# A change to a kernel

A Trainium2 kernel in raw Bass. Each change is traced through the code before it is run; then its result is given, and at the end why.

## The kernel

This version passes the check below.

~~~python
from contextlib import ExitStack
import concourse.bass as bass
from concourse import mybir
F32 = mybir.dt.float32
I32 = mybir.dt.int32
U32 = mybir.dt.uint32
ALU = mybir.AluOpType
ACT = mybir.ActivationFunctionType
P = 128
def dlrm_tower(nc, dense, ids, tables, w1z, w1d, b1, w2, b2, w3, out):
    B, D = dense.shape
    NT = len(tables)
    NF = NT + 1
    T = B // P
    J, Q = 4, P // 4
    S, MM = 4, (NF + 3) // 4
    H1, H2 = w2.shape
    C1, C2 = H1 // P, H2 // P
    GF = 4
    groups = [list(range(g, min(g + GF, NF))) for g in range(0, NF, GF)]
    NG = len(groups)
    QB = Q // 2
    with ExitStack() as ctx:
        def sb(name, shape, dt=F32):
            return ctx.enter_context(nc.sbuf_tensor(name, shape, dt))
        def psum(name, shape):
            return ctx.enter_context(nc.psum_tensor(name, shape, F32))
        def sem(name):
            return ctx.enter_context(nc.semaphore(name))
        ids_sb = sb("ids_sb", [P, T, NT], I32)
        rows = sb("rows", [P, T, NF, D])
        feat = sb("feat", [P, B, NF])
        zt = sb("zt", [P, 2, MM, P])
        ident = sb("ident", [P, P])
        w1z_sb = sb("w1z_sb", [P, MM, H1])
        w1d_sb = sb("w1d_sb", [P, H1])
        b1_sb = sb("b1_sb", [P, C1])
        w2_sb = sb("w2_sb", [P, C1, H2])
        b2_sb = sb("b2_sb", [P, C2])
        w3_sb = sb("w3_sb", [P, C2])
        dT = sb("dT", [P, B])
        h1 = sb("h1", [P, C1, P])
        h2 = sb("h2", [P, C2, P])
        y_sb = sb("y_sb", [1, B])
        ps_t = psum("ps_t", [P, 2, 4 * P])
        ps_g = psum("ps_g", [P, 2, 512])
        ps_h1 = psum("ps_h1", [P, C1, P])
        ps_h2 = psum("ps_h2", [P, 512])
        ids_in = sem("ids_in")
        dense_in = sem("dense_in")
        w1_in = sem("w1_in")
        w2_in = sem("w2_in")
        gathered = [[sem(f"gathered_{t}_{g}") for g in range(NG)] for t in range(T)]
        ident_zeroed = sem("ident_zeroed")
        zt_zeroed = sem("zt_zeroed")
        ident_ready = sem("ident_ready")
        transposed = sem("transposed")
        evacuated = sem("evacuated")
        grams = sem("grams")
        z_taken = [sem(f"z_taken_{half}") for half in range(2)]
        l1_done = sem("l1_done")
        h1_ready = sem("h1_ready")
        l2_done = sem("l2_done")
        h2_ready = sem("h2_ready")
        l3_done = sem("l3_done")
        y_ready = sem("y_ready")
        out_done = sem("out_done")
        block = ctx.enter_context(nc.Block())
        @block.sync
        def _(sp):
            sp.dma_start(ids_sb[:], ids.rearrange("(t p) n -> p t n", p=P)).then_inc(ids_in, 16)
            sp.dma_start(rows[:, :, 0, :], dense.rearrange("(t p) d -> p t d", p=P)).then_inc(dense_in, 16)
            sp.dma_start(w1z_sb[:], w1z).then_inc(w1_in, 16)
            sp.dma_start(w1d_sb[:], w1d).then_inc(w1_in, 16)
            sp.dma_start(b1_sb[:], b1).then_inc(w1_in, 16)
            sp.dma_start(w2_sb[:], w2.rearrange("(c p) h -> p c h", p=P)).then_inc(w2_in, 16)
            sp.dma_start(b2_sb[:], b2).then_inc(w2_in, 16)
            sp.dma_start(w3_sb[:], w3).then_inc(w2_in, 16)
            sp.wait_ge(y_ready, T)
            sp.dma_start(out.rearrange("b o -> o b"), y_sb[:]).then_inc(out_done, 16)
            sp.wait_ge(out_done, 16)
        @block.gpsimd
        def _(pool):
            pool.wait_ge(ids_in, 16)
            for t in range(T):
                for g, fs in enumerate(groups):
                    for f in fs:
                        if f > 0:
                            pool.indirect_dma_start(
                                out=rows[:, t, f, :], out_offset=None, in_=tables[f - 1],
                                in_offset=bass.IndirectOffsetOnAxis(ap=ids_sb[:, t, f - 1:f].bitcast(U32), axis=0),
                            ).then_inc(gathered[t][g], 16)
                    if t == 0 and g == 0:
                        pool.memset(ident[:], 0.0).then_inc(ident_zeroed, 1)
                        pool.wait_ge(ident_zeroed, 1)
                        pool.affine_select(out=ident[:], in_=ident[:], compare_op=ALU.not_equal, fill=1.0, base=0,
                                           pattern=[[-1, P]], channel_multiplier=1).then_inc(ident_ready, 1)
        @block.tensor
        def _(pe):
            pe.wait_ge(ident_ready, 1)
            pe.wait_ge(dense_in, 16)
            def transposes(t):
                for g, fs in enumerate(groups):
                    n = t * NG + g
                    pe.wait_ge(gathered[t][g], 16 * len([f for f in fs if f > 0]))
                    if n >= 2:
                        pe.wait_ge(evacuated, n - 1)
                    for i, f in enumerate(fs):
                        last = pe.transpose(ps_t[:, n % 2, i * P:(i + 1) * P], rows[:, t, f, :], ident[:])
                    last.then_inc(transposed, 1)
            def gram(t):
                pe.wait_ge(evacuated, (t + 1) * NG)
                for half in range(2):
                    if t > 0:
                        pe.wait_ge(z_taken[half], t)
                    for q in range(QB):
                        for j in range(J):
                            b = t * P + 32 * j + half * QB + q
                            last = pe.matmul(ps_g[32 * j:32 * j + NF, half, q * NF:(q + 1) * NF],
                                             feat[:, b, :], feat[:, b, :], start=True, stop=True)
                    last.then_inc(grams, 1)
            def tower(t):
                if t == 0:
                    pe.wait_ge(w1_in, 48)
                else:
                    pe.wait_ge(h1_ready, t)
                for half in range(2):
                    pe.wait_ge(z_taken[half], t + 1)
                for c in range(C1):
                    for mm in range(MM):
                        pe.matmul(ps_h1[:, c, :], w1z_sb[:, mm, c * P:(c + 1) * P], zt[:, t % 2, mm, :],
                                  start=(mm == 0), stop=False)
                    last = pe.matmul(ps_h1[:, c, :], w1d_sb[:, c * P:(c + 1) * P], feat[:, t * P:(t + 1) * P, 0],
                                     start=False, stop=True)
                last.then_inc(l1_done, 1)
                if t == 0:
                    pe.wait_ge(w2_in, 48)
                pe.wait_ge(h1_ready, t + 1)
                if t > 0:
                    pe.wait_ge(y_ready, t)
                for c2 in range(C2):
                    for c in range(C1):
                        last = pe.matmul(ps_h2[:, c2 * P:(c2 + 1) * P], w2_sb[:, c, c2 * P:(c2 + 1) * P], h1[:, c, :],
                                         start=(c == 0), stop=(c == C1 - 1))
                last.then_inc(l2_done, 1)
                pe.wait_ge(h2_ready, t + 1)
                for c2 in range(C2):
                    last = pe.matmul(ps_h2[0:1, C2 * P:(C2 + 1) * P], w3_sb[:, c2:c2 + 1], h2[:, c2, :],
                                     start=(c2 == 0), stop=(c2 == C2 - 1))
                last.then_inc(l3_done, 1)
            for t in range(T):
                transposes(t)
                gram(t)
                tower(t)
        def z_copy(copy, t, half):
            for s in range(S):
                k = len(range(s, NF, 4))
                for j in range(J):
                    src = ps_g[32 * j:32 * j + NF, half, 0:QB * NF].rearrange("p (q m) -> p m q", m=NF)[:, s:NF:4, :]
                    b0 = 32 * j + half * QB
                    dst = zt[32 * s:32 * s + NF, t % 2, 0:k, b0:b0 + QB]
                    last = copy(dst, src)
            last.then_inc(z_taken[half], 1)
        @block.vector
        def _(dve):
            dve.memset(zt[:], 0.0).then_inc(zt_zeroed, 1)
            dve.wait_ge(zt_zeroed, 1)
            for t in range(T):
                for g, fs in enumerate(groups):
                    n = t * NG + g
                    dve.wait_ge(transposed, n + 1)
                    dve.tensor_copy(feat[:, t * P:(t + 1) * P, fs[0]:fs[-1] + 1].rearrange("p b f -> p f b"),
                                    ps_t[:, n % 2, 0:len(fs) * P].rearrange("p (f b) -> p f b", b=P),
                                    ).then_inc(evacuated, 1)
                if t >= 2:
                    dve.wait_ge(l1_done, t - 1)
                dve.wait_ge(grams, 2 * t + 1)
                z_copy(dve.tensor_copy, t, 0)
        @block.scalar
        def _(act):
            act.wait_ge(zt_zeroed, 1)
            for t in range(T):
                if t >= 2:
                    act.wait_ge(l1_done, t - 1)
                act.wait_ge(grams, 2 * t + 2)
                z_copy(act.copy, t, 1)
                act.wait_ge(l1_done, t + 1)
                if t > 0:
                    act.wait_ge(l2_done, t)
                else:
                    act.wait_ge(w1_in, 48)
                for c in range(C1):
                    last = act.activation(h1[:, c, :], ps_h1[:, c, :], ACT.Relu, bias=b1_sb[:, c:c + 1])
                last.then_inc(h1_ready, 1)
                act.wait_ge(l2_done, t + 1)
                if t > 0:
                    act.wait_ge(l3_done, t)
                else:
                    act.wait_ge(w2_in, 48)
                for c2 in range(C2):
                    last = act.activation(h2[:, c2, :], ps_h2[:, c2 * P:(c2 + 1) * P], ACT.Relu, bias=b2_sb[:, c2:c2 + 1])
                last.then_inc(h2_ready, 1)
                act.wait_ge(l3_done, t + 1)
                act.copy(y_sb[:, t * P:(t + 1) * P], ps_h2[0:1, C2 * P:(C2 + 1) * P]).then_inc(y_ready, 1)
def kernel(**inputs):
    import numpy as np
    import concourse.bacc as bacc
    from concourse import mybir as mb
    from concourse.bass_utils import run_bass_kernel_spmd
    names = [f"tbl_{i}" for i in range(sum(n.startswith("tbl_") for n in inputs))]
    nf = len(names) + 1
    w1 = np.asarray(inputs["W_top1"])
    h1 = w1.shape[1]
    n0, m0 = np.triu_indices(nf, k=1)
    w1z = np.zeros((128, (nf + 3) // 4, h1), w1.dtype)
    w1z[32 * (m0 % 4) + n0, m0 // 4] = w1[:len(n0)]
    arrays = {
        "dense": inputs["r_dense"], "ids": inputs["ids"],
        **{n: inputs[n] for n in names},
        "w1z": w1z, "w1d": w1[len(n0):], "b1": np.asarray(inputs["b_top1"]).reshape(-1, 128).T,
        "w2": inputs["W_top2"], "b2": np.asarray(inputs["b_top2"]).reshape(-1, 128).T,
        "w3": np.asarray(inputs["W_top3"]).reshape(-1, 128).T,
    }
    arrays = {n: np.ascontiguousarray(a) for n, a in arrays.items()}
    nc = bacc.Bacc("TRN2", target_bir_lowering=False, num_devices=1)
    a = {n: nc.dram_tensor(n, x.shape, mb.dt.from_np(x.dtype), kind="ExternalInput").ap() for n, x in arrays.items()}
    out = nc.dram_tensor("out", (arrays["dense"].shape[0], 1), mb.dt.float32, kind="ExternalOutput").ap()
    dlrm_tower(nc, a["dense"], a["ids"], [a[n] for n in names], a["w1z"], a["w1d"], a["b1"], a["w2"], a["b2"], a["w3"], out)
    r = run_bass_kernel_spmd(nc, [arrays], core_ids=[0])
    return r.results[0]["out"]
~~~

## The check

Each version is built for the chip and then run in the instruction-level simulator with its race detector on. The run must end, and the outputs must be finite and agree with the reference within bounds. A version can fail by a data race, a semaphore race, a deadlock, NaN or inf, wrong values, a read of memory that it has not written, or a refusal by the build. The simulator fills memory that was never written with NaN and refuses most reads of bytes that still belong to an earlier tile.

## Change 1, to the kernel above

~~~diff
--- before.py
+++ after.py
@@ -2,24 +2,37 @@
 import concourse.bass as bass
 from concourse import mybir
 F32 = mybir.dt.float32
+F32R = mybir.dt.float32r
 I32 = mybir.dt.int32
 U32 = mybir.dt.uint32
 ALU = mybir.AluOpType
 ACT = mybir.ActivationFunctionType
 P = 128
-def dlrm_tower(nc, dense, ids, tables, w1z, w1d, b1, w2, b2, w3, out):
+QUAD = 4
+GROUP = 4
+def table_split(rows):
+    n = next(n for n in range(P, 0, -1) if rows % n == 0)
+    return n, rows // n
+def dlrm_tower(nc, dense, ids, ids_by_table, gathered_tables, picked_tables, table_of_slot,
+               w1z, w1d, w2, b2, w3, out):
     B, D = dense.shape
-    NT = len(tables)
-    NF = NT + 1
+    NG, NK = len(gathered_tables), len(picked_tables)
+    NF = 1 + NG + NK
+    NM = NF - 1
     T = B // P
-    J, Q = 4, P // 4
-    S, MM = 4, (NF + 3) // 4
+    TQ = P // QUAD
+    QROW = QUAD * NM
+    BANK_QUADS = 512 // QROW
+    GJOBS = TQ // BANK_QUADS
+    MM = (NM + 3) // 4
     H1, H2 = w2.shape
-    C1, C2 = H1 // P, H2 // P
-    GF = 4
-    groups = [list(range(g, min(g + GF, NF))) for g in range(0, NF, GF)]
-    NG = len(groups)
-    QB = Q // 2
+    C1 = H1 // P
+    slots = [list(range(g, min(g + GROUP, 1 + NG))) for g in range(0, 1 + NG, GROUP)]
+    TG = len(slots)
+    splits = [table_split(tb.shape[0]) for tb in picked_tables]
+    KP, CMAX = max(n for n, _ in splits), max(c for _, c in splits)
+    PAD = 32 - NF
+    TW = P * NF + PAD
     with ExitStack() as ctx:
         def sb(name, shape, dt=F32):
             return ctx.enter_context(nc.sbuf_tensor(name, shape, dt))
@@ -27,204 +40,349 @@
             return ctx.enter_context(nc.psum_tensor(name, shape, F32))
         def sem(name):
             return ctx.enter_context(nc.semaphore(name))
-        ids_sb = sb("ids_sb", [P, T, NT], I32)
-        rows = sb("rows", [P, T, NF, D])
-        feat = sb("feat", [P, B, NF])
-        zt = sb("zt", [P, 2, MM, P])
+        ids_sb = sb("ids_sb", [P, T, ids.shape[1]], I32)
+        ids_bc = sb("ids_bc", [P, NK, B], I32)
+        row_ids_int = sb("row_ids_int", [P, CMAX], I32)
+        row_ids = {c: sb(f"row_ids_{c}", [P, c]) for c in sorted({c for _, c in splits})}
+        table = sb("table", [P, 2, CMAX * D])
+        table_hi = sb("table_hi", [P, 2, CMAX * D], F32R)
+        table_lo = sb("table_lo", [P, 2, CMAX * D], F32R)
+        onehot = sb("onehot", [P, 2, CMAX, B], F32R)
+        rows = sb("rows", [P, 2, 1 + NG, D])
+        feat = sb("feat", [P, T, TW])
+        gram = sb("gram", [P, TQ, QROW])
+        zt = sb("zt", [P, MM, P])
         ident = sb("ident", [P, P])
         w1z_sb = sb("w1z_sb", [P, MM, H1])
         w1d_sb = sb("w1d_sb", [P, H1])
-        b1_sb = sb("b1_sb", [P, C1])
         w2_sb = sb("w2_sb", [P, C1, H2])
-        b2_sb = sb("b2_sb", [P, C2])
-        w3_sb = sb("w3_sb", [P, C2])
-        dT = sb("dT", [P, B])
-        h1 = sb("h1", [P, C1, P])
-        h2 = sb("h2", [P, C2, P])
-        y_sb = sb("y_sb", [1, B])
-        ps_t = psum("ps_t", [P, 2, 4 * P])
-        ps_g = psum("ps_g", [P, 2, 512])
-        ps_h1 = psum("ps_h1", [P, C1, P])
+        b2_sb = sb("b2_sb", [P, H2])
+        w3_sb = sb("w3_sb", [P, H2])
+        h1 = sb("h1", [P, H1])
+        h1t = sb("h1t", [P, C1, P])
+        h2 = sb("h2", [P, H2])
+        h2w = sb("h2w", [P, H2])
+        y = sb("y", [P, T])
+        ps_t = psum("ps_t", [P, 2, GROUP * P])
+        ps_g = psum("ps_g", [P, 3, 512])
+        ps_h1 = psum("ps_h1", [P, H1])
+        ps_h1t = psum("ps_h1t", [P, C1, P])
         ps_h2 = psum("ps_h2", [P, 512])
         ids_in = sem("ids_in")
-        dense_in = sem("dense_in")
+        ids_bc_in = sem("ids_bc_in")
+        dense_in = [sem(f"dense_in_{n}") for n in range(2)]
+        table_in = [sem(f"table_in_{n}") for n in range(2)]
         w1_in = sem("w1_in")
         w2_in = sem("w2_in")
-        gathered = [[sem(f"gathered_{t}_{g}") for g in range(NG)] for t in range(T)]
+        gathered = [[sem(f"gathered_{t}_{g}") for g in range(TG)] for t in range(T)]
         ident_zeroed = sem("ident_zeroed")
-        zt_zeroed = sem("zt_zeroed")
         ident_ready = sem("ident_ready")
+        pads_zeroed = sem("pads_zeroed")
+        zt_filled = sem("zt_filled")
+        ids_made = sem("ids_made")
+        row_ids_ready = sem("row_ids_ready")
+        hi_ready = sem("hi_ready")
+        lo_ready = sem("lo_ready")
+        onehot_ready = sem("onehot_ready")
+        picked = sem("picked")
+        picked_taken = sem("picked_taken")
         transposed = sem("transposed")
-        evacuated = sem("evacuated")
-        grams = sem("grams")
-        z_taken = [sem(f"z_taken_{half}") for half in range(2)]
+        transposed_taken = sem("transposed_taken")
+        products = sem("products")
+        products_taken = [sem(f"products_taken_{n}") for n in range(2)]
+        z_ready = [sem(f"z_ready_{n}") for n in range(2)]
         l1_done = sem("l1_done")
         h1_ready = sem("h1_ready")
+        h1_transposed = sem("h1_transposed")
+        h1t_ready = sem("h1t_ready")
         l2_done = sem("l2_done")
+        h2_sum = sem("h2_sum")
         h2_ready = sem("h2_ready")
-        l3_done = sem("l3_done")
         y_ready = sem("y_ready")
         out_done = sem("out_done")
         block = ctx.enter_context(nc.Block())
+        def features(t):
+            return feat[:, t, 0:P * NF].rearrange("p (b f) -> p b f", f=NF)
+        def steps(pick, turn, product, l1, l2):
+            for k in range(NK):
+                pick(k)
+            turn(0)
+            product(0)
+            for t in range(1, T):
+                turn(t)
+                l1(t - 1)
+                product(t)
+                l2(t - 1)
+            l1(T - 1)
+            l2(T - 1)
+        def nothing(_):
+            pass
         @block.sync
         def _(sp):
             sp.dma_start(ids_sb[:], ids.rearrange("(t p) n -> p t n", p=P)).then_inc(ids_in, 16)
-            sp.dma_start(rows[:, :, 0, :], dense.rearrange("(t p) d -> p t d", p=P)).then_inc(dense_in, 16)
+            def load_table(k):
+                n, c = splits[k]
+                if k >= 2:
+                    sp.wait_ge(hi_ready, k - 1)
+                    sp.wait_ge(lo_ready, k - 1)
+                src = picked_tables[k].rearrange("(p c) d -> p (c d)", c=c)
+                cut = n // 16 * 16
+                sp.dma_start(table[0:cut, k % 2, 0:c * D], src[0:cut, :]).then_inc(table_in[k % 2], 16)
+                if cut < n:
+                    sp.dma_start(table[cut:n, k % 2, 0:c * D], src[cut:n, :]).then_inc(table_in[k % 2], 16)
+            load_table(0)
+            sp.dma_start(ids_bc[:], ids_by_table.unsqueeze(0).to_broadcast([P, NK, B])).then_inc(ids_bc_in, 16)
+            load_table(1)
+            for t in range(2):
+                sp.dma_start(rows[:, t, 0, :], dense[t * P:(t + 1) * P, :]).then_inc(dense_in[t], 16)
+            for k in range(2, NK):
+                load_table(k)
             sp.dma_start(w1z_sb[:], w1z).then_inc(w1_in, 16)
             sp.dma_start(w1d_sb[:], w1d).then_inc(w1_in, 16)
-            sp.dma_start(b1_sb[:], b1).then_inc(w1_in, 16)
             sp.dma_start(w2_sb[:], w2.rearrange("(c p) h -> p c h", p=P)).then_inc(w2_in, 16)
-            sp.dma_start(b2_sb[:], b2).then_inc(w2_in, 16)
-            sp.dma_start(w3_sb[:], w3).then_inc(w2_in, 16)
-            sp.wait_ge(y_ready, T)
-            sp.dma_start(out.rearrange("b o -> o b"), y_sb[:]).then_inc(out_done, 16)
-            sp.wait_ge(out_done, 16)
+            sp.dma_start(b2_sb[:], b2.to_broadcast([P, H2])).then_inc(w2_in, 16)
+            sp.dma_start(w3_sb[:], w3.to_broadcast([P, H2])).then_inc(w2_in, 16)
+            for t in range(2, T):
+                sp.wait_ge(transposed, TG * (t - 2) + 1)
+                sp.dma_start(rows[:, t % 2, 0, :], dense[t * P:(t + 1) * P, :]).then_inc(dense_in[t % 2], 16)
+            for t in range(T):
+                sp.wait_ge(y_ready, t + 1)
+                sp.dma_start(out[t * P:(t + 1) * P, :], y[:, t:t + 1]).then_inc(out_done, 16)
+            sp.wait_ge(out_done, 16 * T)
         @block.gpsimd
         def _(pool):
+            for n, (c, tile) in enumerate(row_ids.items()):
+                if n > 0:
+                    pool.wait_ge(row_ids_ready, n)
+                pool.iota(row_ids_int[:, 0:c], pattern=[[1, c]], base=0, channel_multiplier=c).then_inc(ids_made, 1)
+                pool.wait_ge(ids_made, n + 1)
+                pool.tensor_copy(tile[:], row_ids_int[:, 0:c]).then_inc(row_ids_ready, 1)
             pool.wait_ge(ids_in, 16)
             for t in range(T):
-                for g, fs in enumerate(groups):
-                    for f in fs:
-                        if f > 0:
+                for g, ss in enumerate(slots):
+                    if t >= 2:
+                        pool.wait_ge(transposed, TG * (t - 2) + g + 1)
+                    for s in ss:
+                        if s > 0:
+                            i = table_of_slot[s]
                             pool.indirect_dma_start(
-                                out=rows[:, t, f, :], out_offset=None, in_=tables[f - 1],
-                                in_offset=bass.IndirectOffsetOnAxis(ap=ids_sb[:, t, f - 1:f].bitcast(U32), axis=0),
+                                out=rows[:, t % 2, s, :], out_offset=None, in_=gathered_tables[s - 1],
+                                in_offset=bass.IndirectOffsetOnAxis(ap=ids_sb[:, t, i:i + 1].bitcast(U32), axis=0),
                             ).then_inc(gathered[t][g], 16)
                     if t == 0 and g == 0:
                         pool.memset(ident[:], 0.0).then_inc(ident_zeroed, 1)
                         pool.wait_ge(ident_zeroed, 1)
                         pool.affine_select(out=ident[:], in_=ident[:], compare_op=ALU.not_equal, fill=1.0, base=0,
                                            pattern=[[-1, P]], channel_multiplier=1).then_inc(ident_ready, 1)
+                        pool.memset(feat[:, :, P * NF:TW], 0.0).then_inc(pads_zeroed, 1)
+        def bank(job):
+            return job % 3
+        def wait_bank(eng, job):
+            last = job - 3
+            if last < 0:
+                return
+            if last < NK:
+                eng.wait_ge(picked_taken, last + 1)
+            else:
+                n = last - NK
+                eng.wait_ge(products_taken[n % 2], n // 2 + 1)
         @block.tensor
         def _(pe):
-            pe.wait_ge(ident_ready, 1)
-            pe.wait_ge(dense_in, 16)
-            def transposes(t):
-                for g, fs in enumerate(groups):
-                    n = t * NG + g
-                    pe.wait_ge(gathered[t][g], 16 * len([f for f in fs if f > 0]))
+            def pick(k):
+                n, c = splits[k]
+                pe.wait_ge(hi_ready, k + 1)
+                pe.wait_ge(lo_ready, k + 1)
+                wait_bank(pe, k)
+                for i in range(c):
+                    pe.wait_ge(onehot_ready, sum(c for _, c in splits[:k]) + i + 1)
+                    for part in (table_hi, table_lo):
+                        last = pe.matmul(ps_g[:, bank(k), :], part[0:n, k % 2, i * D:(i + 1) * D],
+                                         onehot[0:n, k % 2, i, :], start=(i == 0 and part is table_hi),
+                                         stop=(i == c - 1 and part is table_lo))
+                last.then_inc(picked, 1)
+            def turn(t):
+                if t == 0:
+                    pe.wait_ge(ident_ready, 1)
+                for g, ss in enumerate(slots):
+                    n = t * TG + g
+                    if g == 0:
+                        pe.wait_ge(dense_in[t % 2], 16 * (t // 2 + 1))
+                    pe.wait_ge(gathered[t][g], 16 * len([s for s in ss if s > 0]))
                     if n >= 2:
-                        pe.wait_ge(evacuated, n - 1)
-                    for i, f in enumerate(fs):
-                        last = pe.transpose(ps_t[:, n % 2, i * P:(i + 1) * P], rows[:, t, f, :], ident[:])
+                        pe.wait_ge(transposed_taken, n - 1)
+                    for i, s in enumerate(ss):
+                        last = pe.transpose(ps_t[:, n % 2, i * P:(i + 1) * P], rows[:, t % 2, s, :], ident[:])
                     last.then_inc(transposed, 1)
-            def gram(t):
-                pe.wait_ge(evacuated, (t + 1) * NG)
-                for half in range(2):
-                    if t > 0:
-                        pe.wait_ge(z_taken[half], t)
-                    for q in range(QB):
-                        for j in range(J):
-                            b = t * P + 32 * j + half * QB + q
-                            last = pe.matmul(ps_g[32 * j:32 * j + NF, half, q * NF:(q + 1) * NF],
-                                             feat[:, b, :], feat[:, b, :], start=True, stop=True)
-                    last.then_inc(grams, 1)
-            def tower(t):
-                if t == 0:
-                    pe.wait_ge(w1_in, 48)
+            def product(t):
+                if t == 0:
+                    pe.wait_ge(picked_taken, NK)
+                    pe.wait_ge(pads_zeroed, 1)
+                pe.wait_ge(transposed_taken, (t + 1) * TG)
+                for n in range(GJOBS):
+                    job = NK + t * GJOBS + n
+                    wait_bank(pe, job)
+                    for q in range(BANK_QUADS):
+                        b = QUAD * (n * BANK_QUADS + q)
+                        at = feat[:, t, b * NF:b * NF + 32]
+                        quad_all = bass.AP(at.tensor, at.offset, [at.ap[0], [NF, QUAD], [1, 32]])
+                        quad_used = features(t)[:, b:b + QUAD, 1:NF]
+                        last = pe.matmul(ps_g[:, bank(job), q * QROW:(q + 1) * QROW], quad_all, quad_used,
+                                         start=True, stop=True)
+                    last.then_inc(products, 1)
+            def l1(t):
+                if t == 0:
+                    pe.wait_ge(w1_in, 32)
+                    pe.wait_ge(zt_filled, 1)
                 else:
                     pe.wait_ge(h1_ready, t)
-                for half in range(2):
-                    pe.wait_ge(z_taken[half], t + 1)
-                for c in range(C1):
-                    for mm in range(MM):
-                        pe.matmul(ps_h1[:, c, :], w1z_sb[:, mm, c * P:(c + 1) * P], zt[:, t % 2, mm, :],
-                                  start=(mm == 0), stop=False)
-                    last = pe.matmul(ps_h1[:, c, :], w1d_sb[:, c * P:(c + 1) * P], feat[:, t * P:(t + 1) * P, 0],
-                                     start=False, stop=True)
-                last.then_inc(l1_done, 1)
-                if t == 0:
-                    pe.wait_ge(w2_in, 48)
+                for n in range(2):
+                    pe.wait_ge(z_ready[n], t + 1)
+                for mm in range(MM):
+                    pe.matmul(ps_h1[:], zt[:, mm, :], w1z_sb[:, mm, :], start=(mm == 0), stop=False)
+                pe.matmul(ps_h1[:], features(t)[:, :, 0], w1d_sb[:], start=False, stop=True).then_inc(l1_done, 1)
+            def l2(t):
                 pe.wait_ge(h1_ready, t + 1)
                 if t > 0:
-                    pe.wait_ge(y_ready, t)
-                for c2 in range(C2):
-                    for c in range(C1):
-                        last = pe.matmul(ps_h2[:, c2 * P:(c2 + 1) * P], w2_sb[:, c, c2 * P:(c2 + 1) * P], h1[:, c, :],
-                                         start=(c == 0), stop=(c == C1 - 1))
+                    pe.wait_ge(h1t_ready, t)
+                for c in range(C1):
+                    last = pe.transpose(ps_h1t[:, c, :], h1[:, c * P:(c + 1) * P], ident[:])
+                last.then_inc(h1_transposed, 1)
+                if t == 0:
+                    pe.wait_ge(w2_in, 48)
+                else:
+                    pe.wait_ge(h2_sum, t)
+                pe.wait_ge(h1t_ready, t + 1)
+                for c in range(C1):
+                    last = pe.matmul(ps_h2[:, 0:H2], h1t[:, c, :], w2_sb[:, c, :], start=(c == 0), stop=(c == C1 - 1))
                 last.then_inc(l2_done, 1)
-                pe.wait_ge(h2_ready, t + 1)
-                for c2 in range(C2):
-                    last = pe.matmul(ps_h2[0:1, C2 * P:(C2 + 1) * P], w3_sb[:, c2:c2 + 1], h2[:, c2, :],
-                                     start=(c2 == 0), stop=(c2 == C2 - 1))
-                last.then_inc(l3_done, 1)
-            for t in range(T):
-                transposes(t)
-                gram(t)
-                tower(t)
-        def z_copy(copy, t, half):
-            for s in range(S):
-                k = len(range(s, NF, 4))
-                for j in range(J):
-                    src = ps_g[32 * j:32 * j + NF, half, 0:QB * NF].rearrange("p (q m) -> p m q", m=NF)[:, s:NF:4, :]
-                    b0 = 32 * j + half * QB
-                    dst = zt[32 * s:32 * s + NF, t % 2, 0:k, b0:b0 + QB]
-                    last = copy(dst, src)
-            last.then_inc(z_taken[half], 1)
+            steps(pick, turn, product, l1, l2)
+        def products_out(eng, copy, t, who):
+            for n in range(GJOBS):
+                job = t * GJOBS + n
+                if job % 2 != who:
+                    continue
+                if t > 0:
+                    for other in range(2):
+                        eng.wait_ge(z_ready[other], t)
+                eng.wait_ge(products, job + 1)
+                copy(gram[:, n * BANK_QUADS:(n + 1) * BANK_QUADS, :],
+                     ps_g[:, bank(NK + job), 0:BANK_QUADS * QROW].rearrange("p (q c) -> p q c", c=QROW),
+                     ).then_inc(products_taken[who], 1)
+        def pairs_out(eng, copy, t, who):
+            for other in range(2):
+                eng.wait_ge(products_taken[other], (t + 1) * GJOBS // 2)
+            if t > 0:
+                eng.wait_ge(l1_done, t)
+            for s in range(4):
+                k = len(range(s, NM, 4))
+                for i in range(QUAD):
+                    if (i + s) % 2 == who:
+                        src = gram[32 * i:32 * i + NF, :, i * NM:(i + 1) * NM][:, :, s:NM:4].rearrange("p q m -> p m q")
+                        dst = zt[32 * s:32 * s + NF, 0:k, :].rearrange("p m (q i) -> p m q i", i=QUAD)[:, :, :, i]
+                        last = copy(dst, src)
+            last.then_inc(z_ready[who], 1)
         @block.vector
         def _(dve):
-            dve.memset(zt[:], 0.0).then_inc(zt_zeroed, 1)
-            dve.wait_ge(zt_zeroed, 1)
-            for t in range(T):
-                for g, fs in enumerate(groups):
-                    n = t * NG + g
+            def pick(k):
+                n, c = splits[k]
+                if k == 0:
+                    dve.wait_ge(ids_bc_in, 16)
+                    dve.wait_ge(row_ids_ready, len(row_ids))
+                if k >= 2:
+                    dve.wait_ge(picked, k - 1)
+                for i in range(c):
+                    dve.tensor_scalar(onehot[0:n, k % 2, i, :], ids_bc[0:n, k, :], row_ids[c][0:n, i:i + 1], None,
+                                      ALU.is_equal).then_inc(onehot_ready, 1)
+                    if i == 0:
+                        dve.wait_ge(hi_ready, k + 1)
+                        dve.tensor_tensor(table_lo[0:n, k % 2, 0:c * D], table[0:n, k % 2, 0:c * D],
+                                          table_hi[0:n, k % 2, 0:c * D].bitcast(F32), ALU.subtract).then_inc(lo_ready, 1)
+            def turn(t):
+                if t == 0:
+                    dve.memset(zt[:], 1.0).then_inc(zt_filled, 1)
+                    dve.wait_ge(zt_filled, 1)
+                for g, ss in enumerate(slots):
+                    n = t * TG + g
                     dve.wait_ge(transposed, n + 1)
-                    dve.tensor_copy(feat[:, t * P:(t + 1) * P, fs[0]:fs[-1] + 1].rearrange("p b f -> p f b"),
-                                    ps_t[:, n % 2, 0:len(fs) * P].rearrange("p (f b) -> p f b", b=P),
-                                    ).then_inc(evacuated, 1)
-                if t >= 2:
-                    dve.wait_ge(l1_done, t - 1)
-                dve.wait_ge(grams, 2 * t + 1)
-                z_copy(dve.tensor_copy, t, 0)
+                    dve.tensor_copy(features(t)[:, :, ss[0]:ss[-1] + 1].rearrange("p b f -> p f b"),
+                                    ps_t[:, n % 2, 0:len(ss) * P].rearrange("p (f b) -> p f b", b=P),
+                                    ).then_inc(transposed_taken, 1)
+            def product(t):
+                products_out(dve, dve.tensor_copy, t, 0)
+                pairs_out(dve, dve.tensor_copy, t, 0)
+            def l2(t):
+                if t == 0:
+                    dve.wait_ge(w2_in, 48)
+                dve.wait_ge(l2_done, t + 1)
+                dve.tensor_tensor(h2[:], ps_h2[:, 0:H2], b2_sb[:], ALU.add).then_inc(h2_sum, 1)
+                dve.wait_ge(h2_sum, t + 1)
+                dve.scalar_tensor_tensor(out=h2w[:], in0=h2[:], scalar=0.0, in1=w3_sb[:], op0=ALU.max, op1=ALU.mult,
+                                         accum_out=y[:, t:t + 1]).then_inc(y_ready, 1)
+            steps(pick, turn, product, nothing, l2)
         @block.scalar
         def _(act):
-            act.wait_ge(zt_zeroed, 1)
-            for t in range(T):
-                if t >= 2:
-                    act.wait_ge(l1_done, t - 1)
-                act.wait_ge(grams, 2 * t + 2)
-                z_copy(act.copy, t, 1)
+            def take_pick(k):
+                act.wait_ge(picked, k + 1)
+                act.copy(feat[:, :, 0:P * NF].rearrange("p t (b f) -> p t b f", f=NF)[:, :, :, 1 + NG + k],
+                         ps_g[:, bank(k), :].rearrange("p (t b) -> p t b", t=T)).then_inc(picked_taken, 1)
+            def pick(k):
+                n, c = splits[k]
+                act.wait_ge(table_in[k % 2], 32 * (k // 2 + 1) if n % 16 else 16 * (k // 2 + 1))
+                if k >= 2:
+                    act.wait_ge(picked, k - 1)
+                act.copy(table_hi[0:n, k % 2, 0:c * D], table[0:n, k % 2, 0:c * D]).then_inc(hi_ready, 1)
+                if k > 0:
+                    take_pick(k - 1)
+                if k == NK - 1:
+                    take_pick(k)
+                    act.wait_ge(zt_filled, 1)
+            def product(t):
+                products_out(act, act.copy, t, 1)
+                pairs_out(act, act.copy, t, 1)
+            def l1(t):
                 act.wait_ge(l1_done, t + 1)
                 if t > 0:
+                    act.wait_ge(h1_transposed, t)
+                act.activation(h1[:], ps_h1[:], ACT.Relu).then_inc(h1_ready, 1)
+            def l2(t):
+                act.wait_ge(h1_transposed, t + 1)
+                if t > 0:
                     act.wait_ge(l2_done, t)
-                else:
-                    act.wait_ge(w1_in, 48)
-                for c in range(C1):
-                    last = act.activation(h1[:, c, :], ps_h1[:, c, :], ACT.Relu, bias=b1_sb[:, c:c + 1])
-                last.then_inc(h1_ready, 1)
-                act.wait_ge(l2_done, t + 1)
-                if t > 0:
-                    act.wait_ge(l3_done, t)
-                else:
-                    act.wait_ge(w2_in, 48)
-                for c2 in range(C2):
-                    last = act.activation(h2[:, c2, :], ps_h2[:, c2 * P:(c2 + 1) * P], ACT.Relu, bias=b2_sb[:, c2:c2 + 1])
-                last.then_inc(h2_ready, 1)
-                act.wait_ge(l3_done, t + 1)
-                act.copy(y_sb[:, t * P:(t + 1) * P], ps_h2[0:1, C2 * P:(C2 + 1) * P]).then_inc(y_ready, 1)
+                act.copy(h1t[:], ps_h1t[:]).then_inc(h1t_ready, 1)
+            steps(pick, nothing, product, l1, l2)
+PICKED = 6
 def kernel(**inputs):
     import numpy as np
     import concourse.bacc as bacc
     from concourse import mybir as mb
     from concourse.bass_utils import run_bass_kernel_spmd
     names = [f"tbl_{i}" for i in range(sum(n.startswith("tbl_") for n in inputs))]
-    nf = len(names) + 1
+    by_size = sorted(range(len(names)), key=lambda i: inputs[names[i]].shape[0])
+    picked = sorted(by_size[:PICKED])
+    by_gather = sorted(by_size[PICKED:])
+    table_of_slot = [None] + by_gather + picked
+    nf = len(table_of_slot)
     w1 = np.asarray(inputs["W_top1"])
-    h1 = w1.shape[1]
-    n0, m0 = np.triu_indices(nf, k=1)
-    w1z = np.zeros((128, (nf + 3) // 4, h1), w1.dtype)
-    w1z[32 * (m0 % 4) + n0, m0 // 4] = w1[:len(n0)]
+    first, second = np.triu_indices(nf, k=1)
+    pair_at = np.zeros((nf, nf), int)
+    pair_at[first, second] = np.arange(len(first))
+    feature = np.array([0] + [1 + i for i in table_of_slot[1:]])
+    a, b = feature[first], feature[second]
+    w1z = np.zeros((128, (nf + 2) // 4, w1.shape[1]), w1.dtype)
+    w1z[32 * ((second - 1) % 4) + first, (second - 1) // 4] = w1[pair_at[np.minimum(a, b), np.maximum(a, b)]]
+    w1z[nf, 0] = inputs["b_top1"]
+    ids = np.asarray(inputs["ids"])
     arrays = {
-        "dense": inputs["r_dense"], "ids": inputs["ids"],
+        "dense": inputs["r_dense"], "ids": ids, "ids_by_table": ids.T[picked],
         **{n: inputs[n] for n in names},
-        "w1z": w1z, "w1d": w1[len(n0):], "b1": np.asarray(inputs["b_top1"]).reshape(-1, 128).T,
-        "w2": inputs["W_top2"], "b2": np.asarray(inputs["b_top2"]).reshape(-1, 128).T,
-        "w3": np.asarray(inputs["W_top3"]).reshape(-1, 128).T,
+        "w1z": w1z, "w1d": w1[len(first):], "w2": inputs["W_top2"],
+        "b2": np.asarray(inputs["b_top2"])[None, :], "w3": np.asarray(inputs["W_top3"]).T,
     }
-    arrays = {n: np.ascontiguousarray(a) for n, a in arrays.items()}
+    arrays = {n: np.ascontiguousarray(x) for n, x in arrays.items()}
     nc = bacc.Bacc("TRN2", target_bir_lowering=False, num_devices=1)
-    a = {n: nc.dram_tensor(n, x.shape, mb.dt.from_np(x.dtype), kind="ExternalInput").ap() for n, x in arrays.items()}
+    ap = {n: nc.dram_tensor(n, x.shape, mb.dt.from_np(x.dtype), kind="ExternalInput").ap() for n, x in arrays.items()}
     out = nc.dram_tensor("out", (arrays["dense"].shape[0], 1), mb.dt.float32, kind="ExternalOutput").ap()
-    dlrm_tower(nc, a["dense"], a["ids"], [a[n] for n in names], a["w1z"], a["w1d"], a["b1"], a["w2"], a["b2"], a["w3"], out)
+    dlrm_tower(nc, ap["dense"], ap["ids"], ap["ids_by_table"], [ap[names[i]] for i in by_gather],
+               [ap[names[i]] for i in picked], table_of_slot, ap["w1z"], ap["w1d"], ap["w2"], ap["b2"], ap["w3"], out)
     r = run_bass_kernel_spmd(nc, [arrays], core_ids=[0])
     return r.results[0]["out"]
~~~

### Trace

1. Hunks in order.
- Header: F32R is added, with `QUAD`, `GROUP` and `table_split`; the signature splits the tables into gathered and picked.
- Sizes: `NM = NF - 1`, `QROW = 4*NM`, `BANK_QUADS`, `GJOBS`, `TW = P*NF + PAD`.
- SBUF: new `ids_bc`, `row_ids*`, `table*`, `onehot`, `gram`, `h1t`, `h2w`, `y`; `rows` has two slots, `zt` one; b1 goes.
- PSUM: `ps_t` 2 banks, `ps_g` 3, `ps_h1`, `ps_h1t`, `ps_h2`.
- Semaphores: per-slot `dense_in` and `table_in`, `picked*`, `products*`, `z_ready`, `h1t_ready`, `h2_sum`.
- Each engine's program is rewritten around `steps`.
- Host: tables reordered by size, `w1z` permuted, the bias put in a `w1z` row.

2. Sizes. The pick writes `ps_g[:, bank(k), :]`, 512 columns, from `onehot` of width B, so B=512 and T=4. The row slice `w1d` and the 128-row transposes give D=128. NF is not printed; 27 is used as a sample (NM=26, QROW=104, BANK_QUADS=4, GJOBS=8, PAD=5, MM=7). PSUM with H1=512 is 2+3+1+1+1 = 8 banks, which fits. The SBUF total depends on `CMAX`, whose table sizes are not printed, so it cannot be formed.

3. Host permutation. Slot s holds table `table_of_slot[s]`; the gather uses `gathered_tables[s - 1]` with ids column `table_of_slot[s]`, and the picked slot `1 + NG + k` uses `ids.T[picked]`. `pair_at[min, max]` recovers the original row of w1. The row index `32*((second-1)%4)+first`, `(second-1)//4` must match `zt`: the copy places moving column m = second-1 at block s=m%4, index m//4, partition 32s+first. They match, and `(nf+2)//4` equals `(NM+3)//4`.

4. Bias. `w1z[nf, 0] = b_top1` needs `zt[27, 0, :]` equal to 1. `dve.memset(zt[:], 1.0)` sets it, and the copies write only 32s to 32s+26. Other unused entries are finite and meet zero weights.

5. Pick arithmetic. `iota` gives p*c+i, the row held at partition p, chunk i of `"(p c) d -> p (c d)"`. `is_equal` against an fp32 pointer scalar makes the onehot. Every pick operand is written as F32R; hi plus lo (`table - hi`) restores the value. `start` is on the first hi, `stop` on the last lo, one open group in the bank.

6. Pick order. k=0: ACT waits `table_in`, copies hi; DVE makes chunk 0, waits `hi_ready` 1, makes lo; PE waits hi, lo and `onehot_ready`. k=2: `load_table` waits hi and lo at 1, so table slot 0 has been read; ACT and DVE wait `picked` 1 before overwriting slot 0. k=5: PE waits `picked_taken` 3, freeing bank 2 from job 2. ACT evacuates k-1 only after issuing hi for k, so no cycle forms.

7. Does `table_in` count right? The wait is `32 * (k // 2 + 1) if n % 16 else 16 * (k // 2 + 1)`. That is exact when all tables sharing a parity split alike; a mix of 16 and 32 would give the wrong threshold, and n below 16 would make an empty transfer. The table sizes are not printed, so this stays a residual risk. Within one table, waiting for the full sum of two transfers is sound.

8. Gathers and dense rows. At t=2 the gather of group g waits `transposed` TG*0+g+1, so the group in that slot has been read. SP's dense load waits `TG*(t-2)+1`, the group that holds slot 0; PE waits `dense_in[0]` 32. The second increment follows a transpose that itself waited for 16, so no wait can be met by the wrong increment. The pool waits neither on picks nor on the tower.

9. Products. The hand-made AP steps `[NF, 4], [1, 32]` from b*NF, with 128 stationary columns. Last sample: 127*27+32 = 3461 = TW, in bounds. Tail bytes come from the pool memset, covered by `pads_zeroed`; other windows read the next sample of the same t, covered by `transposed_taken` (t+1)*TG and `picked_taken` NK. Later dimensions stay within one partition's row. Output rows 32i+f and columns i*NM+m hold the wanted diagonal blocks. Each matmul opens and closes its own columns, so another start clears nothing still needed.

10. Bank reuse. Job 6 waits `picked_taken` 4; job 9 (last=6, n=0) waits `products_taken[0]` 1; job 10 waits `products_taken[1]` 1; the last, job 37, has n=28, so `products_taken[0]` 15. DVE takes even jobs and ACT odd ones, matching those counts.

11. `gram` and `zt`. Copies at t>0 wait both `z_ready` at t before overwriting `gram`; `pairs_out` waits both `products_taken` at 4(t+1), its own included, and `l1_done` t before overwriting `zt`. `last` carries the increment for earlier copies on the same queue; the Trainium skill's PSUM page calls ScalarE and VectorE queues strict FIFO. The two engines' destinations differ in i for each s, so they are disjoint. ACT waits `zt_filled` before its first write.

12. Tower. `ps_h1` is guarded by `h1_ready` t, `h1` by `h1_transposed` t, `ps_h1t` by `h1t_ready` t, `h1t` by `l2_done` t and `ps_h2` by `h2_sum` t. Weight counts: w1 has two transfers, 32; w2 has three, 48.

13. Same-engine dependences on DVE. `h2` written then read: `dve.wait_ge(h2_sum, t + 1)` closes it, as the skill's VectorE page demands. At t=3 the add overwrites `h2` after the t=2 reader with no semaphore of its own between; the reader was issued earlier in the same in-order pipe, and that page has an unheld next op start after the pipe empties. `h2w` is only overwritten, never read. Both inputs start at partition 0, so the quadrant hang does not apply. The printed lines do not show what `accum_out` combines; a sum is needed, and the skill does not say.

14. Deadlock. For t=1: PE runs turn(1), l1(0), product(1), l2(0); ACT runs l1(0), product(1), l2(0); DVE runs turn(1), product(1), l2(0). Each wait points to work earlier in this common order. PE l2(0) waits `h1t_ready` 1, which ACT posts after product(1), already issued by PE. The tail l1(3), l2(3) is the same without a turn or a product. SP's late dense loads wait only on earlier transposes, and the weights precede them.

15. Weighing. No fault follows from the printed lines. The riskiest new access is the overlapping stationary window past each block, closed by `TW = P * NF + PAD` and `pe.wait_ge(pads_zeroed, 1)`. Residual doubt lies in unseen table sizes (`table_in` thresholds, SBUF total) and `accum_out`. The forecast is a pass.

Verdict before the run: it passes the check (chance of passing: 79 in 100).

### Result

The version was refused by the build.

~~~text
AssertionError: matmul: the stationary operand (lhsT) lowers to [[13844, 128], [27, 4], [1, 32]], which must be a [K, M] pattern with exactly one free dimension (got 3 dims including the partition dim); slice or rearrange lhsT so its free dims merge (the compiler back end: "RHS AP can only have one free dimension")
  line 189, in dlrm_tower: @block.tensor
  line 258, in _: steps(pick, turn, product, l1, l2)
  line 110, in steps: product(0)
  line 229, in product: last = pe.matmul(ps_g[:, bank(job), q * QROW:(q + 1) * QROW], quad_all, quad_used,
~~~

## Trying a fix

The message says that the stationary operand has two free dimensions where the build takes one. `quad_all` is built as `bass.AP(..., [at.ap[0], [NF, QUAD], [1, 32]])`; with NF = 27 that is `[27, 4], [1, 32]`. Each window has 32 columns but starts only 27 after the last, so the two dimensions overlap and cannot merge. The 13844 is one partition row, T * TW = 4 * 3461. Step 9 accepted this pattern on its bounds, initialization and partition stepping. One repair is 128 evenly spaced columns that still put sample i at output partition 32 * i. A sample pitch of 32 in `feat` supplies them and keeps one matmul per four samples; a plain slice at pitch 27 would put blocks at partition 27 * i. Every pad column must then be zeroed, and every view of `feat` must use the new pitch. The other stationary operands have one free dimension each.

~~~diff
--- before.py
+++ after.py
@@ -32,6 +32,6 @@
     splits = [table_split(tb.shape[0]) for tb in picked_tables]
     KP, CMAX = max(n for n, _ in splits), max(c for _, c in splits)
-    PAD = 32 - NF
-    TW = P * NF + PAD
+    FW = 32
+    TW = P * FW
     with ExitStack() as ctx:
         def sb(name, shape, dt=F32):
@@ -103,5 +103,5 @@
         block = ctx.enter_context(nc.Block())
         def features(t):
-            return feat[:, t, 0:P * NF].rearrange("p (b f) -> p b f", f=NF)
+            return feat[:, t, :].rearrange("p (b f) -> p b f", f=FW)[:, :, 0:NF]
         def steps(pick, turn, product, l1, l2):
             for k in range(NK):
@@ -175,5 +175,5 @@
                         pool.affine_select(out=ident[:], in_=ident[:], compare_op=ALU.not_equal, fill=1.0, base=0,
                                            pattern=[[-1, P]], channel_multiplier=1).then_inc(ident_ready, 1)
-                        pool.memset(feat[:, :, P * NF:TW], 0.0).then_inc(pads_zeroed, 1)
+                        pool.memset(feat[:].rearrange("p t (b f) -> p t b f", f=FW)[:, :, :, NF:FW], 0.0).then_inc(pads_zeroed, 1)
         def bank(job):
             return job % 3
@@ -224,6 +224,5 @@
                     for q in range(BANK_QUADS):
                         b = QUAD * (n * BANK_QUADS + q)
-                        at = feat[:, t, b * NF:b * NF + 32]
-                        quad_all = bass.AP(at.tensor, at.offset, [at.ap[0], [NF, QUAD], [1, 32]])
+                        quad_all = feat[:, t, b * FW:(b + QUAD) * FW]
                         quad_used = features(t)[:, b:b + QUAD, 1:NF]
                         last = pe.matmul(ps_g[:, bank(job), q * QROW:(q + 1) * QROW], quad_all, quad_used,
@@ -324,5 +323,5 @@
             def take_pick(k):
                 act.wait_ge(picked, k + 1)
-                act.copy(feat[:, :, 0:P * NF].rearrange("p t (b f) -> p t b f", f=NF)[:, :, :, 1 + NG + k],
+                act.copy(feat[:].rearrange("p t (b f) -> p t b f", f=FW)[:, :, :, 1 + NG + k],
                          ps_g[:, bank(k), :].rearrange("p (t b) -> p t b", t=T)).then_inc(picked_taken, 1)
             def pick(k):
~~~

The stationary slice is now 128 contiguous columns, so it has one free dimension, and block i still lands at partition 32 * i. Zeroed pads feed only unused rows, and `pads_zeroed` already orders them before the first product. `feat` grows by 4 * (4096 - 3461) * 4 = 10160 bytes per partition, which could overflow SBUF if `CMAX` is large. Later code such as `accum_out` and the F32R writes has not been built yet. Those risks weigh moderately against a pass. Chance of passing: 77 in 100.

The patched version failed with a data race.

~~~text
RaceCondition: Single-core race (core 0)
WRITE(h2) without proper synchronization with prior op READ(h2) which is DVE instruction #133, but this WRITE is only synchronized with DVE instructions through #132.
Prior Instruction I-1141 : DVE TensorScalarPtr wait:S[h2_sum]>=3 out=[dt.float32@h2w_set:[[256, 128], [1, 256]], dt.float32@y_set+2:[[4, 128], [1, 1]]] in=[dt.float32@h2_set:[[256, 128], [1, 256]], 0, dt.float32@w3_sb_set:[[256, 128], [1, 256]]] op0=AluOpType.max reverse0=False op1=AluOpType.mult reverse1=False apply_transpose=False is_tensor_scalar_addr=False is_scalar_tensor_tensor=True is_tensor_tensor_scan=False negate_second_output=False  update:S[y_ready]++1
[cut]
~~~

### A second try, on top of the first

The run shows the first fault gone: the build accepts the stationary operand, and a data race that it hid now shows. The printed prior op is the `scalar_tensor_tensor` that waits `h2_sum` >= 3, so t = 2; it reads `h2`, writes `h2w` and raises `y_ready`. The message is cut before the writer, which from the code is the `tensor_tensor` of t = 3. Step 13 saw this pair and trusted queue order. For t = 1 and 2 a whole product phase, with its waits, lies between; in the tail l2(3) follows l2(2) directly on DVE. The add waits only `l2_done`, which reaches back to DVE through `h2_sum` 3, the add at #132, not the reader at #133. A wait on the previous reader's own increment, `y_ready` >= t, repairs it. It also orders the repeated writes of `h2w`.

~~~diff
--- before.py
+++ after.py
@@ -313,4 +313,6 @@
                 if t == 0:
                     dve.wait_ge(w2_in, 48)
+                if t > 0:
+                    dve.wait_ge(y_ready, t)
                 dve.wait_ge(l2_done, t + 1)
                 dve.tensor_tensor(h2[:], ps_h2[:, 0:H2], b2_sb[:], ALU.add).then_inc(h2_sum, 1)
~~~

The t-th increment of `y_ready` comes from the reader at t - 1, already issued on DVE, so the wait completes and orders the `h2` and `h2w` overwrites after it. DVE is its only raiser and SP waits at least t + 1, so no count changes and no cycle forms. The other reused buffers have a wait that leads back to their last user. The values, with `accum_out` and the F32R rounding, are still unproven. Chance of passing: 87 in 100.

The patched version passed the check.

The run confirms both patches together; neither wait nor layout was run on a chip. They cure the two faults: the window is one run of 128 columns with one matmul per four samples kept, and the add at t waits for the reader at t - 1. The price is 10160 bytes per partition and one more wait in each round after the first. The zeroed pads were not tested alone. The code shows no other place to mend.

## Why change 1 failed

The deciding rule comes from the build's message: a stationary operand is a [K, M] pattern with one free dimension. Two dimensions merge only where the outer step equals the inner count times the inner step. Before the change the product matmul took `feat[:, b, :]`, a contiguous slice of one sample, so the question did not arise.

The second rule comes from the race message: a write must be synchronized with an earlier read of the same bytes even when both are on DVE, since their order in the queue is not counted. Unless an explicit drain stands between the two, the wait must lead back to the increment of the reader itself or of a later compute operation on its engine, as the waits of the product phase do for t = 1 and 2; one that covers only the operation in front of the reader is too short. Before the change ACT overwrote `h2` only after `act.wait_ge(l3_done, t)`, which covered its last reader on the TensorEngine. The change made reader and writer share DVE and gave the pair no such wait.

On a chip. The build refuses this version, so no program exists and nothing reaches a chip.

The trace in hindsight. Step 9 reached the first line and checked bounds, initialization and partition stepping, but took "128 stationary columns" as a legal lhsT without testing its form. Its sample NF = 27 turned out to be the true value, so 27 against 32 was there to compare. The contrast was the cue: `zt[:, mm, :]`, `h1t[:, c, :]` and even the strided `features(t)[:, :, 0]` have one free step, and `quad_all` alone was hand-built with two. Step 15 named the window as the riskiest access but closed it with padding and a semaphore, which answer only bounds and initialization.

Step 13 found the overwrite of `h2` at t = 3 and excused it. The VectorE page says that a next op that is not held starts earlier, so the emptying of the pipe does not close it; the run of the first patch reported the race. Step 13's other doubt, `accum_out`, is answered by the patched version, whose outputs agreed with the reference.

Step 1 overstates one point that did not matter: only the tensor, vector and scalar programs call `steps`; the sync and gpsimd programs do not.

To carry over. When a change builds a matmul's stationary operand by hand from overlapping or gapped windows, check that its free dimensions merge into one step (outer step equal to inner step times count), besides its bounds and who wrote its bytes. When a buffer is reused on one engine, look for an explicit drain or a wait that leads back to the increment of the last reader, or of a later compute operation on that engine, above all in the tail of a pipeline, where the phases that lay between are gone.
